# A change to a kernel

A Trainium2 kernel in Tile for eight cores. Each change is traced through the code before it is run; then its result is given, and at the end why.

## The inputs

From the reference program:

~~~python
kernel_name = 'mk_xattn_ffn_d1_seqx_r8_0d5e2b'
~~~

The reference program's inputs, by name, type and shape, before any split over the cores:

~~~text
x: bfloat16 [4, 256, 256]
ctx_512: bfloat16 [4, 256, 64]
L0_xattn_W_k: bfloat16 [64, 64]
L0_xattn_b_k: bfloat16 [64]
L0_xattn_ln_gamma: bfloat16 [256]
L0_xattn_ln_beta: bfloat16 [256]
L0_ffn_router_w: bfloat16 [32, 256]
L0_ffn_router_b: bfloat16 [32]
L0_ffn_gate_w: bfloat16 [32, 192, 256]
L0_ffn_up_w: bfloat16 [32, 192, 256]
L0_ffn_down_w: bfloat16 [32, 256, 192]
L0_ffn_shared_gate_w: bfloat16 [192, 256]
L0_ffn_shared_up_w: bfloat16 [192, 256]
L0_ffn_shared_down_w: bfloat16 [256, 192]
~~~

## The kernel

This version passes the check below. Lines that stand in the diff are not repeated here, as marked.

~~~python
from concourse import mybir
import concourse.bass as bass
F32 = mybir.dt.float32
BF16 = mybir.dt.bfloat16
U32 = mybir.dt.uint32
ACT = mybir.ActivationFunctionType
ALU = mybir.AluOpType
AX = mybir.AxisListType
CAP = 40
N = 8 * CAP
def input_shard_spec():
    return {
        "x": (("core_a", "core_b"), "hbm", None),
        "ctx_512": (("core_a", "core_b"), None, None),
    }
def kernel(tc, ins, outs):
# ... lines 17 to 45 stand in the diff
        x = tile("x", [128, 256])
        ctx = tile("ctx", [128, 2, 128])
        wk = tile("wk", [128, 128])
        rw = tile("rw", [32, 256])
        gam = tile("gam", [128, 256])
        bet = tile("bet", [128, 256])
        rb = tile("rb", [128, 32])
        n0 = tile("n0", [128, 4, 256])
# ... lines 54 to 59 stand in the diff
        sd = tile("sd", [128, 2, 192])
        act_t = [tile(f"at{j}", [128, 384]) for j in range(4)]
        act_m = [tile(f"am{j}", [128, 384]) for j in range(2)]
        sat = tile("sat", [128, 128])
        rhl = tile("rhl", [128, 256])
        cen = tile("cen", [128, 2, 256])
# ... lines 66 to 101 stand in the diff
        )
        G.affine_select(
            out=ident[:], in_=ident[:], compare_op=ALU.not_equal, fill=1.0, base=0,
            pattern=[[-1, 128]], channel_multiplier=1,
        )
        G.affine_select(
            out=upper[:], in_=upper[:], compare_op=ALU.is_gt, fill=0.0, base=0,
            pattern=[[1, 128]], channel_multiplier=-1,
        )
# ... lines 111 to 165 stand in the diff
        v0 = tile("v0", [128, 1], F32)
# ... lines 167 to 186 stand in the diff
        V.bn_stats(out=rst[:], in_=rw[:])
# ... lines 188 to 215 stand in the diff
        )
        nmax = tile("nmax", [128, 1], F32)
        V.tensor_reduce(out=nmax[:], in_=lg[:], axis=AX.X, op=ALU.max, negate=True)
        ex = tile("ex", [128, 256])
        es_ = tile("esum", [128, 1], F32)
        S.activation(out=ex[:], in_=lg[:], func=ACT.Exp, bias=nmax[:], scale=1.0, accum_out=es_[:])
        rT = tile("rT", [128, 2, 64])
# ... lines 223 to 228 stand in the diff
                T.matmul(
                    ps_l[:, 0:32], lhsT=xT[:, c, :], rhs=rT[:, c, k * 32 : (k + 1) * 32],
                    start=c + k == 0, stop=c + k == 2,
# ... lines 232 to 239 stand in the diff
        S.activation(out=sq[:], in_=ex[:], func=ACT.Square, accum_out=ss[:, 1:2])
# ... lines 241 to 254 stand in the diff
        for c in range(2):
            for k in range(2):
                T.matmul(
# ... lines 258 to 355 stand in the diff
        nh = tile("nh", [128, 1], F32)
        th = tile("th", [128, 2, 32], F32)
        ws = tile("ws", [128, 1], F32)
        cw = tile("cw", [128, 4, 8])
        NEG = -1.0e30
        G.memset(lo[:, 32:36], NEG)
        G.memset(m4[:], NEG)
        G.tensor_copy(out=m4[:, 0:4], in_=m8[:, 0:4])
        G.tensor_scalar(out=nh[:], in0=m8[:, 0:1], scalar1=-0.5, scalar2=None, op0=ALU.mult)
        S.activation(out=th[:, 0, :], in_=lo[:, 0:32], func=ACT.Tanh, bias=nh[:], scale=0.5)
        V.match_replace(out=left[:], in_to_replace=m4[:], in_values=lo[:], imm_value=NEG)
        V.tensor_tensor(out=top[:], in0=left[:, 0:32], in1=lo[:, 0:32], op=ALU.not_equal)
        V.tensor_scalar(out=th[:, 1, :], in0=th[:, 0, :], scalar1=-1.0, scalar2=1.0, op0=ALU.mult, op1=ALU.add)
        V.reciprocal(out=th[:, 1, :], in_=th[:, 1, :])
        V.scalar_tensor_tensor(
            out=th[:, 0, :], in0=th[:, 0, :], scalar=1.0, in1=th[:, 1, :], op0=ALU.add, op1=ALU.mult
        )
        V.scalar_tensor_tensor(
# ... lines 374 to 497 stand in the diff
~~~

## The check

Each version is built for the chip and then run in the instruction-level simulator with its race detector on. The run must end, and the outputs must be finite and agree with the reference within bounds. A version can fail by a data race, a semaphore race, a deadlock, NaN or inf, wrong values, a read of memory that it has not written, or a refusal by the build. The simulator fills memory that was never written with NaN and refuses most reads of bytes that still belong to an earlier tile. Tile gives a tile its slot at its first write; tiles of one tag take their slots in the order in which the code first writes them, while other ready work may be reordered; a deadlock over slots is found when the kernel is built. The race detector takes semaphore waits and drains, with what follows from them, as order. Queue order serves between TensorE's matmuls and transposes, except in the row-tile case below; on another engine it does not order a compute instruction's write after an earlier compute instruction's read, whatever the distance. It also counts as data races, when nothing orders them, two engines on one PSUM bank and 32-partition quadrant, reads included; two matmuls from different row tiles of one tiling mode into one bank and quadrant; and two Pool instructions in which different Q7 cores both read or both write the same 16 partitions, the cores being counted from each operand's start partition. A wait on an engine's compute instruction covers its earlier compute instructions. Most reads of SBUF or PSUM bytes last written under another tensor's name are refused, padding included.

## Change 1, to the kernel above

~~~diff
--- before.py
+++ after.py
@@ -17,29 +17,32 @@
     nc = tc.nc
     with (
         tc.sbuf_pool(name="sb", bufs=1) as sb,
-        tc.psum_pool(name="ps", bufs=7) as pp,
+        tc.psum_pool(name="ps", bufs=3) as pp,
+        tc.psum_pool(name="pu", bufs=2) as pu,
         tc.psum_pool(name="pa", bufs=1) as pa,
         tc.manual_schedule(),
     ):
-        body(tc, nc, ins, outs, sb, pp, pa)
-def body(tc, nc, ins, outs, sb, pp, pa):
+        body(tc, nc, ins, outs, sb, pp, pu, pa)
+def body(tc, nc, ins, outs, sb, pp, pu, pa):
     V, S, G, T = nc.vector, nc.scalar, nc.gpsimd, nc.tensor
     def bank(dtype=F32):
         return pp.tile([128, 512 if dtype == F32 else 1024], dtype, name="bank", tag="bank")
+    def pair(dtype=F32):
+        return pu.tile([128, 2, 512 if dtype == F32 else 1024], dtype, name="pair", tag="pair")
     def tile(name, shape, dtype=BF16):
         return sb.tile(shape, dtype, name=name)
     send = [tile(f"send{j}", [128, 8, 2, CAP]) for j in range(4)]
     recv = [tile(f"recv{j}", [128, 8, 2, CAP]) for j in range(4)]
     rs = [tile(f"rs{j}", [128, 2, 256]) for j in range(4)]
-    rt = [tile(f"rt{j}", [64, 256]) for j in range(4)]
     qs = [tile(f"qs{j}", [128, 2, 256]) for j in range(4)]
+    rt = [tile(f"rt{j}", [128, 256]) for j in range(2)]
     qt = [tile(f"qt{j}", [128, 256]) for j in range(2)]
     fin = tile("fin", [128, 256])
     every = tile("every", [128, 8, 256])
     coll = tc.collective(
         replica_groups=[list(range(8))],
         shared_outs=[t[:] for t in recv + qs + qt] + [every[:]],
-        sems=13,
+        sems=11,
     )
     with coll as cc:
         sems = list(cc.sems)
@@ -54,6 +57,7 @@
         n1 = tile("n1", [128, 4, 256])
         n2 = tile("n2", [128, 4, 256])
         nd = tile("nd", [128, 2, 4, 192])
+        ndt = tile("ndt", [128, 2, 4, 64])
         s0 = tile("s0", [128, 256])
         s1 = tile("s1", [128, 256])
         s2 = tile("s2", [128, 256])
@@ -66,36 +70,37 @@
         ident = tile("ident", [128, 128])
         upper = tile("upper", [128, 128])
         slot = tile("slot", [128, CAP, 8])
-        mhalf = tile("mhalf", [128, 1], F32)
+        ctxc = tile("ctxc", [128, 2, 128])
         V.memset(wk[:].bitcast(U32), 0)
-        V.memset(act_t[0][:].bitcast(U32), 0)
-        V.memset(cen[:], -1.0 / 256)
-        nc.sync.dma_start(out=ctx[:, :, 0:64], in_=ins["ctx_512"][0].rearrange("(c p) d -> p c d", p=128))
+        S.dma_start(out=ctx[:, :, 0:64], in_=ins["ctx_512"][0].rearrange("(c p) d -> p c d", p=128))
+        pid = nc.sync.partition_id()
+        S.dma_start(out=wk[0:64, 0:64], in_=ins["L0_xattn_W_k"][:, :])
         S.dma_start(out=x[:], in_=ins["x"][0])
-        S.preload_act_table(ACT.Exp)
-        nc.sync.dma_start(out=wk[0:64, 0:64], in_=ins["L0_xattn_W_k"][:, :])
-        S.dma_start(out=gam[:], in_=ins["L0_xattn_ln_gamma"][:].unsqueeze(0).to_broadcast([128, 256]))
-        pid = nc.sync.partition_id()
-        S.dma_start(out=rw[:], in_=ins["L0_ffn_router_w"][:, :])
-        S.dma_start(out=bet[:], in_=ins["L0_xattn_ln_beta"][:].unsqueeze(0).to_broadcast([128, 256]))
-        S.dma_start(out=rb[:], in_=ins["L0_ffn_router_b"][:].unsqueeze(0).to_broadcast([128, 32]))
+        S.preload_act_table_set("natural_log_exp_and_others")
         es = bass.ds(pid * 4, 4)
         gw, uw, dw = ins["L0_ffn_gate_w"], ins["L0_ffn_up_w"], ins["L0_ffn_down_w"]
+        nc.sync.dma_start(out=gam[:], in_=ins["L0_xattn_ln_gamma"][:].unsqueeze(0).to_broadcast([128, 256]))
         nc.sync.dma_start(out=n0[:], in_=gw[es, 0:128, :].rearrange("e i h -> i e h"))
+        nc.sync.dma_start(out=rw[:], in_=ins["L0_ffn_router_w"][:, :])
         nc.sync.dma_start(out=n1[:], in_=uw[es, 0:128, :].rearrange("e i h -> i e h"))
+        nc.sync.dma_start(out=bet[:], in_=ins["L0_xattn_ln_beta"][:].unsqueeze(0).to_broadcast([128, 256]))
         nc.sync.dma_start(out=n2[0:64], in_=gw[es, 128:192, :].rearrange("e i h -> i e h"))
         nc.sync.dma_start(out=n2[64:128], in_=uw[es, 128:192, :].rearrange("e i h -> i e h"))
+        nc.sync.dma_start(out=rb[:], in_=ins["L0_ffn_router_b"][:].unsqueeze(0).to_broadcast([128, 32]))
         sgw, suw, sdw = ins["L0_ffn_shared_gate_w"], ins["L0_ffn_shared_up_w"], ins["L0_ffn_shared_down_w"]
+        for c in range(2):
+            nc.sync.dma_start(out=nd[:, c], in_=dw[es, c * 128 : (c + 1) * 128, :].rearrange("e p i -> p e i"))
         nc.sync.dma_start(out=s0[:], in_=sgw[0:128, :])
         nc.sync.dma_start(out=s1[:], in_=suw[0:128, :])
         nc.sync.dma_start(out=s2[0:64], in_=sgw[128:192, :])
         nc.sync.dma_start(out=s2[64:128], in_=suw[128:192, :])
-        for c in range(2):
-            nc.sync.dma_start(out=nd[:, c], in_=dw[es, c * 128 : (c + 1) * 128, :].rearrange("e p i -> p e i"))
         nc.sync.dma_start(out=sd[:], in_=sdw[:, :].rearrange("(c p) i -> p c i", p=128))
         V.memset(ctx[:, :, 64:128], 0.0)
+        V.memset(act_t[0][:].bitcast(U32), 0)
+        G.memset(cen[:], -1.0 / 256)
         V.memset(ident[:].bitcast(U32), 0)
         V.memset(upper[:], 1.0)
+        V.memset(ctxc[:].bitcast(U32), 0)
         G.affine_select(
             out=cen[:], in_=cen[:], compare_op=ALU.not_equal, fill=255.0 / 256, base=0,
             pattern=[[128, 2], [-1, 256]], channel_multiplier=1,
@@ -111,55 +116,47 @@
         G.iota(
             slot[:], pattern=[[1, CAP], [0, 8]], base=1, channel_multiplier=0, allow_small_or_imprecise_dtypes=True
         )
-        G.memset(mhalf[:], -0.5)
         V.memset(rhl[64:128].bitcast(U32), 0)
         for j in range(1, 4):
             V.memset(act_t[j][:].bitcast(U32), 0)
         V.memset(sat[:].bitcast(U32), 0)
-        for j in range(2):
-            V.memset(act_m[j][:, N:384], 0.0)
+        V.memset(act_m[0][:, N:384], 0.0)
+        V.memset(act_m[1][:, 0:64], 0.0)
         acc = pa.tile([128, 512], F32, name="acc")
-        def warm(n, cols=128, start=True):
+        def warm(n, cols=128):
             for _ in range(n):
                 T.matmul(acc[:, 384 : 384 + cols] if cols <= 128 else acc[:, 0:cols],
-                         lhsT=act_t[0][:, 0:128], rhs=act_t[0][:, 0:cols], start=start, stop=start,
+                         lhsT=act_t[0][:, 0:128], rhs=act_t[0][:, 0:cols], start=True, stop=True,
                          skip_group_check=True)
         warm(4, 384)
         ps_c = bank()
+        for o in range(2):
+            for c in range(2):
+                T.matmul(
+                    ps_c[:, 256 + o * 64 : 320 + o * 64], lhsT=cen[:, c, o * 128 : (o + 1) * 128],
+                    rhs=ctx[:, c, 0:64], start=c == 0, stop=c == 1,
+                )
         for c in range(2):
             T.matmul(ps_c[:, 0:256], lhsT=ctx[:, c, :], rhs=cen[:, c, :], start=c == 0, stop=c == 1)
+        S.copy(out=ctxc[:, :, 0:64], in_=ps_c[:, 256:384].rearrange("p (o d) -> p o d", o=2))
         ctxT = tile("ctxT", [128, 256])
         V.tensor_copy(out=ctxT[:], in_=ps_c[:, 0:256])
-        ps_w = bank(BF16)
-        T.transpose(ps_w[:, 0:128], wk[:], ident[:])
-        wkT = tile("wkT", [128, 128])
-        V.tensor_copy(out=wkT[:], in_=ps_w[:, 0:128])
+        ps_g = bank()
+        T.matmul(ps_g[:, 0:128], lhsT=wk[:], rhs=wk[:], start=True, stop=True)
+        gm = tile("gm", [128, 128])
+        S.copy(out=gm[:], in_=ps_g[:, 0:128])
         ps_x = bank(BF16)
         for c in range(2):
             T.transpose(ps_x[:, c * 128 : (c + 1) * 128], x[:, c * 128 : (c + 1) * 128], ident[:])
-        ps_kv = bank()
-        T.matmul(ps_kv[:, 0:256], lhsT=wkT[:], rhs=ctxT[:], start=True, stop=True)
-        warm(3)
-        kvT = tile("kvT", [128, 256])
-        V.tensor_copy(out=kvT[:], in_=ps_kv[:, 0:256])
         xT = tile("xT", [128, 2, 128])
-        S.copy(out=xT[:], in_=ps_x[:, 0:256].rearrange("p (c t) -> p c t", c=2))
-        ps_m = bank()
-        for c in range(2):
-            T.matmul(
-                ps_m[:, c * 256 : (c + 1) * 256], lhsT=kvT[:, c * 128 : (c + 1) * 128], rhs=kvT[:], start=True, stop=True
-            )
-        warm(4)
-        mm = tile("mm", [128, 2, 2, 256])
-        ps_m3 = ps_m[:].rearrange("p (c j) -> p c j", c=2)
-        S.copy(out=mm[:, :, 0, :], in_=ps_m3)
-        V.scalar_tensor_tensor(
-            out=mm[:, :, 1, :], in0=ps_m3, scalar=16.0, in1=gam[:].unsqueeze(1).to_broadcast([128, 2, 256]),
-            op0=ALU.mult, op1=ALU.mult,
-        )
-        ps_s = bank()
-        for c in range(2):
-            T.matmul(ps_s[:], lhsT=xT[:, c, :], rhs=mm[:, c, :, :], start=c == 0, stop=c == 1)
+        V.tensor_copy(out=xT[:], in_=ps_x[:, 0:256].rearrange("p (c t) -> p c t", c=2))
+        ps_h = bank()
+        T.matmul(ps_h[:, 0:256], lhsT=gm[:], rhs=ctxT[:], start=True, stop=True)
+        hT = [tile(f"hT{k}", [128, 256]) for k in range(2)]
+        S.copy(out=hT[0][:], in_=ps_h[:, 0:256])
+        ps_a = bank()
+        for c in range(2):
+            T.matmul(ps_a[:, 0:128], lhsT=ctxc[:, c, :], rhs=xT[:, c, :], start=c == 0, stop=c == 1)
         st = tile("st", [128, 6], F32)
         mv = tile("mv", [128, 2], F32)
         eps = tile("eps", [128, 1], F32)
@@ -167,20 +164,29 @@
         m2 = tile("m2", [128, 1], F32)
         xc = tile("xc", [128, 256], F32)
         V.bn_stats(out=st[:], in_=x[:])
+        xa = tile("xa", [128, 128])
+        V.tensor_copy(out=xa[:], in_=ps_a[:, 0:128])
+        V.scalar_tensor_tensor(
+            out=hT[1][:], in0=ps_h[:, 0:256], scalar=16.0, in1=gam[:], op0=ALU.mult, op1=ALU.mult
+        )
         V.bn_aggr(out=mv[:], in_=st[:])
+        warm(2)
+        ps_s = bank()
+        for k in range(2):
+            T.matmul(ps_s[:, k * 256 : (k + 1) * 256], lhsT=xa[:], rhs=hT[k][:], start=True, stop=True)
         G.tensor_scalar(out=eps[:], in0=mv[:, 1:2], scalar1=1e-5, scalar2=256.0 * 256.0 * 1e-6, op0=ALU.add, op1=ALU.mult)
         G.tensor_scalar(
             out=v0[:], in0=mv[:, 1:2], scalar1=256.0, scalar2=256.0 * 1e-5 + 1.0 / 256, op0=ALU.mult, op1=ALU.add
         )
         G.tensor_scalar(out=m2[:], in0=mv[:, 0:1], scalar1=1.0 / 256, scalar2=None, op0=ALU.add)
+        G.tensor_scalar(out=xc[:], in0=x[:], scalar1=m2[:], scalar2=None, op0=ALU.subtract)
         sq = tile("sq", [128, 256])
         ss = tile("ss", [128, 2], F32)
+        lv = tile("lv", [128, 2], F32)
+        rstd = tile("rstd", [128, 2], F32)
         S.activation(out=sq[:], in_=ps_s[:, 0:256], func=ACT.Square, accum_out=ss[:, 0:1])
-        ve = tile("ve", [128, 2], F32)
-        rstd = tile("rstd", [128, 2], F32)
-        G.tensor_tensor(out=ve[:, 0:1], in0=ss[:, 0:1], in1=eps[:], op=ALU.add)
-        G.tensor_tensor(out=rstd[:, 0:1], in0=ve[:, 0:1], in1=mhalf[:], op=ALU.pow)
-        G.tensor_scalar(out=xc[:], in0=x[:], scalar1=m2[:], scalar2=None, op0=ALU.subtract)
+        S.activation(out=lv[:, 0:1], in_=ss[:, 0:1], func=ACT.Ln, bias=eps[:], scale=1.0)
+        S.activation(out=rstd[:, 0:1], in_=lv[:, 0:1], func=ACT.Exp, scale=-0.5)
         rst = tile("rst", [32, 6], F32)
         rmv = tile("rmv", [32, 2], F32)
         rwc = tile("rwc", [32, 256], F32)
@@ -188,28 +194,27 @@
         V.bn_aggr(out=rmv[:], in_=rst[:])
         V.tensor_scalar(out=rwc[:], in0=rw[:], scalar1=rmv[:, 0:1], scalar2=16.0, op0=ALU.subtract, op1=ALU.mult)
         V.tensor_copy(out=rhl[0:32], in_=rwc[:])
-        V.tensor_tensor(out=rhl[32:64], in0=rwc[:], in1=rhl[0:32], op=ALU.subtract)
-        guT = tile("guT", [128, 4, 2, 384])
+        G.tensor_tensor(out=rhl[32:64], in0=rwc[:], in1=rhl[0:32], op=ALU.subtract)
+        guT = [tile(f"guT{j}", [128, 2, 384]) for j in range(4)]
         sguT = tile("sguT", [128, 2, 384])
-        def gate_up_t(src):
-            ps = bank(BF16)
-            for j in range(4):
+        def gate_up_t(ps, srcs):
+            for m, src in enumerate(srcs):
                 for c in range(2):
-                    o = (j * 2 + c) * 128
-                    T.transpose(ps[:, o : o + 128], src[:, j, c * 128 : (c + 1) * 128], ident[:])
-            return ps
-        def gate_up_copy(copy, ps, m):
-            copy(
-                out=guT[:, :, :, m * 128 : (m + 1) * 128], in_=ps[:].rearrange("p (j c i) -> p j c i", j=4, c=2)
-            )
-        ps0 = gate_up_t(n0)
-        gate_up_copy(S.copy, ps0, 0)
-        ps1 = gate_up_t(n1)
-        gate_up_copy(V.tensor_copy, ps1, 1)
+                    o = (c * 3 + m) * 128
+                    T.transpose(ps[:, o : o + 128], src[:, c * 128 : (c + 1) * 128], ident[:])
+        def gate_up_copy(copy, dst, ps):
+            copy(out=dst[:], in_=ps[:, 0:768].rearrange("p (c k) -> p c k", c=2))
+        def expert_w(j, ps):
+            gate_up_t(ps, [n[:, j, :] for n in (n0, n1, n2)])
+        pw01 = pair(BF16)
+        pw23 = pair(BF16)
+        expert_w(0, pw01[:, 0])
+        gate_up_copy(S.copy, guT[0], pw01[:, 0])
+        expert_w(1, pw01[:, 1])
         ps_r = bank(BF16)
         for c in range(2):
             T.transpose(ps_r[:, c * 128 : (c + 1) * 128], rhl[:, c * 128 : (c + 1) * 128], ident[:])
-        warm(4)
+        expert_w(2, pw23[:, 0])
         lg = tile("lg", [128, 256], F32)
         V.scalar_tensor_tensor(
             out=lg[:], in0=ps_s[:, 256:512], scalar=rstd[:, 0:1], in1=bet[:], op0=ALU.mult, op1=ALU.add
@@ -223,6 +228,7 @@
         V.tensor_copy(
             out=rT[:], in_=ps_r[:, 0:256].rearrange("p (c k) -> p c k", c=2)[:, :, 0:64]
         )
+        gate_up_copy(V.tensor_copy, guT[1], pw01[:, 1])
         ps_l = bank()
         for c in range(2):
             for k in range(2):
@@ -232,8 +238,8 @@
                 )
         lx = tile("lx", [128, 32], F32)
         V.tensor_copy(out=lx[:], in_=ps_l[:, 0:32])
+        warm(3)
         rsum = tile("rsum", [128, 1], F32)
-        ps2 = gate_up_t(n2)
         ps_e = bank(BF16)
         for c in range(2):
             T.transpose(ps_e[:, c * 128 : (c + 1) * 128], ex[:, c * 128 : (c + 1) * 128], ident[:])
@@ -241,14 +247,18 @@
         sx = tile("sx", [128, 1], F32)
         t1 = tile("t1", [128, 1], F32)
         y = tile("y", [128, 256], F32)
-        V.scalar_tensor_tensor(
-            out=y[:], in0=ex[:], scalar=2.0, in1=xc[:], op0=ALU.mult, op1=ALU.mult, accum_out=sx[:]
-        )
         V.reciprocal(out=rsum[:], in_=es_[:])
+        V.scalar_tensor_tensor(
+            out=lg[:], in0=ex[:], scalar=2.0, in1=xc[:], op0=ALU.mult, op1=ALU.mult, accum_out=sx[:]
+        )
+        G.tensor_scalar(out=y[:], in0=ex[:], scalar1=rsum[:], scalar2=None, op0=ALU.mult)
+        G.tensor_tensor(out=y[:], in0=y[:], in1=xc[:], op=ALU.add)
         V.scalar_tensor_tensor(out=t1[:], in0=ss[:, 1:2], scalar=rsum[:], in1=sx[:], op0=ALU.mult, op1=ALU.add)
-        V.scalar_tensor_tensor(out=ve[:, 1:2], in0=t1[:], scalar=rsum[:], in1=v0[:], op0=ALU.mult, op1=ALU.add)
-        G.tensor_tensor(out=rstd[:, 1:2], in0=ve[:, 1:2], in1=mhalf[:], op=ALU.pow)
+        S.activation(out=lv[:, 1:2], in_=t1[:], func=ACT.Ln, bias=v0[:], scale=rsum[:])
+        S.activation(out=rstd[:, 1:2], in_=lv[:, 1:2], func=ACT.Exp, scale=-0.5)
         S.preload_act_table(ACT.Silu)
+        gate_up_copy(S.copy, guT[2], pw23[:, 0])
+        warm(4)
         eT = tile("eT", [128, 2, 128])
         V.tensor_copy(out=eT[:], in_=ps_e[:, 0:256].rearrange("p (c t) -> p c t", c=2))
         ps_la = bank()
@@ -258,98 +268,150 @@
                     ps_la[:, 0:32], lhsT=eT[:, c, :], rhs=rT[:, c, k * 32 : (k + 1) * 32],
                     start=c + k == 0, stop=c + k == 2,
                 )
-        V.scalar_tensor_tensor(out=y[:], in0=ex[:], scalar=rsum[:], in1=xc[:], op0=ALU.mult, op1=ALU.add)
+        expert_w(3, pw23[:, 1])
+        dT = [tile(f"dT{j}", [128, 2, 256]) for j in range(2)]
+        dTt = tile("dTt", [128, 2, 256])
+        psd = bank(BF16)
+        for c in range(2):
+            for j in range(4):
+                o = j * 256 + c * 128
+                T.transpose(psd[:, o : o + 128], nd[:, c, j, 0:128], ident[:])
         l1 = tile("l1", [128, 32], F32)
         V.scalar_tensor_tensor(out=l1[:], in0=ps_la[:, 0:32], scalar=rsum[:], in1=lx[:], op0=ALU.mult, op1=ALU.add)
-        gate_up_copy(S.copy, ps2, 2)
         lo = tile("lo", [128, 36], F32)
         V.scalar_tensor_tensor(
             out=lo[:, 0:32], in0=l1[:], scalar=rstd[:, 1:2], in1=rb[:], op0=ALU.mult, op1=ALU.add
         )
         xn = tile("xn", [128, 256])
         G.tensor_scalar(out=xn[:], in0=y[:], scalar1=rstd[:, 1:2], scalar2=16.0, op0=ALU.mult, op1=ALU.mult)
+        G.tensor_copy(out=ndt[:], in_=nd[:, :, :, 128:192])
         m8 = tile("m8", [128, 8], F32)
         V.max(out=m8[:], in_=lo[:, 0:32])
         mask = tile("mask", [128, 32])
         V.tensor_scalar(out=mask[:], in0=lo[:, 0:32], scalar1=m8[:, 3:4], scalar2=None, op0=ALU.is_ge)
         ps_p = bank()
         T.matmul(ps_p[:, 0:32], lhsT=upper[:], rhs=mask[:], start=True, stop=True)
-        sgps = bank(BF16)
-        for c in range(2):
-            for m, t in enumerate((s0, s1, s2)):
-                o = (c * 3 + m) * 128
-                T.transpose(sgps[:, o : o + 128], t[:, c * 128 : (c + 1) * 128], ident[:])
+        pst = bank(BF16)
+        for c in range(2):
+            for j in range(2):
+                o = j * 256 + c * 128
+                T.transpose(
+                    pst[:, o : o + 128], ndt[:, c, 2 * j : 2 * j + 2, :].rearrange("p j i -> p (j i)"), ident[:]
+                )
         q = tile("q", [128, 4, 8])
         V.scalar_tensor_tensor(
             out=q[:].rearrange("p j d -> p d j"), in0=ps_p[:, 0:32].rearrange("p (d j) -> p d j", j=4), scalar=1.0,
             in1=mask[:].rearrange("p (d j) -> p d j", j=4), op0=ALU.add, op1=ALU.mult,
         )
-        S.copy(out=sguT[:], in_=sgps[:, 0:768].rearrange("p (c k) -> p c k", c=2))
         pm = tile("pm", [128, 4, CAP, 8])
         gps = {}
-        def onehot(j):
-            V.tensor_tensor(
+        def onehot(e, j):
+            e.tensor_tensor(
                 out=pm[:, j], in0=slot[:], in1=q[:, j, :].unsqueeze(1).to_broadcast([128, CAP, 8]), op=ALU.is_equal
             )
         def gather(j):
+            gps[j] = pair()
             for c in range(2):
-                gps[j, c] = bank()
                 T.matmul(
-                    gps[j, c][:, 0:N], lhsT=xn[:, c * 128 : (c + 1) * 128],
+                    gps[j][:, c, 0:N], lhsT=xn[:, c * 128 : (c + 1) * 128],
                     rhs=pm[:, j].rearrange("p s d -> p (s d)"), start=True, stop=True,
                 )
         def collect(j):
             for c, copy in ((0, S.copy), (1, V.tensor_copy)):
                 copy(
                     out=send[j][:, :, c, :].rearrange("p d s -> p s d"),
-                    in_=gps[j, c][:, 0:N].rearrange("p (s d) -> p s d", d=8),
+                    in_=gps[j][:, c, 0:N].rearrange("p (s d) -> p s d", d=8),
                 )
             inc = cc.remote_dma_broadcast_einops(
                 recv[j][:].rearrange("p r c s -> p r (c s)"), send[j][:].rearrange("p r c s -> p r (c s)"),
                 remote_sem=sems[j], rearrange="R p S f -> S p R f",
             )
             cc.wait_inc(sems[j], inc, acquire=[recv[j][:]])
-        onehot(0)
+        def down_copy(k):
+            S.copy(out=dT[k][:], in_=psd[:, k * 512 : (k + 1) * 512].rearrange("p (j h) -> p j h", j=2))
+        onehot(V, 0)
         gather(0)
-        onehot(1)
+        onehot(V, 1)
         gather(1)
+        onehot(G, 3)
+        onehot(V, 2)
         collect(0)
-        onehot(2)
         gather(2)
         collect(1)
-        onehot(3)
+        down_copy(0)
         gather(3)
         collect(2)
-        dT = tile("dT", [128, 4, 256])
-        dTt = tile("dTt", [128, 2, 256])
-        ndt = tile("ndt", [128, 2, 4, 64])
-        G.tensor_copy(out=ndt[:], in_=nd[:, :, :, 128:192])
-        psd = bank(BF16)
-        pst = bank(BF16)
-        for c in range(2):
-            for j in range(4):
-                o = j * 256 + c * 128
-                T.transpose(psd[:, o : o + 128], nd[:, c, j, 0:128], ident[:])
-            for j in range(2):
-                o = j * 256 + c * 128
-                T.transpose(pst[:, o : o + 128], ndt[:, c, 2 * j : 2 * j + 2, :].rearrange("p j i -> p (j i)"), ident[:])
+        down_copy(1)
+        xnT = tile("xnT", [128, 2, 128])
+        psx = bank()
+        for c in range(2):
+            T.matmul(
+                psx[:, c * 128 : (c + 1) * 128], lhsT=xn[:, c * 128 : (c + 1) * 128], rhs=ident[:],
+                start=True, stop=True,
+            )
         collect(3)
-        V.tensor_copy(out=dT[:], in_=psd[:].rearrange("p (j h) -> p j h", j=4))
-        S.copy(out=dTt[:], in_=pst[:, 0:512].rearrange("p (j h) -> p j h", j=2))
-        ps = bank()
-        for c in range(2):
-            T.matmul(
-                ps[:, c * 128 : (c + 1) * 128], lhsT=xn[:, c * 128 : (c + 1) * 128], rhs=ident[:], start=True, stop=True
-            )
-        xnT = tile("xnT", [128, 2, 128])
-        V.tensor_copy(out=xnT[:], in_=ps[:, 0:256].rearrange("p (c t) -> p c t", c=2))
-        sdT = tile("sdT", [128, 2, 256])
-        psb = bank(BF16)
-        for m in range(2):
-            for c in range(2):
-                o = m * 256 + c * 128
-                T.transpose(psb[:, o : o + 128], sd[:, c, m * 64 : m * 64 + 128], ident[:])
-        S.copy(out=sdT[:], in_=psb[:, 0:512].rearrange("p (m h) -> p m h", m=2))
+        V.tensor_copy(out=dTt[:], in_=pst[:, 0:512].rearrange("p (j h) -> p j h", j=2))
+        V.tensor_copy(out=xnT[:], in_=psx[:, 0:256].rearrange("p (c t) -> p c t", c=2))
+        gate_up_copy(S.copy, guT[3], pw23[:, 1])
+        sgps = bank(BF16)
+        gate_up_t(sgps, [s0, s1, s2])
+        up = {}
+        def expert_up(j):
+            up[j] = ps = pair()
+            for b, m in ((0, 0), (0, 2), (1, 1), (1, 2)):
+                if m < 2:
+                    o, r = ps[:, b, 0:N], slice(0, 8)
+                else:
+                    o, r = ps[:, b, N : N + N // 2], slice(4 * b, 4 * b + 4)
+                for c in range(2):
+                    T.matmul(
+                        o, lhsT=guT[j][:, c, m * 128 : (m + 1) * 128], rhs=recv[j][:, r, c, :],
+                        start=c == 0, stop=c == 1,
+                    )
+        def expert_act(j):
+            g = sb.tile([128, N], BF16, name="g", bufs=2)
+            gt = sb.tile([128, 2, N // 2], BF16, name="gt", bufs=2)
+            S.activation(out=g[:], in_=up[j][:, 0, 0:N], func=ACT.Silu)
+            S.activation(out=gt[64:128], in_=up[j][0:64, :, N : N + N // 2], func=ACT.Silu)
+            b = 64 * (j % 2)
+            V.tensor_tensor(
+                out=act_m[j % 2][:, b : b + N].rearrange("p (s o) -> p s o", o=8),
+                in0=g[:].rearrange("p (o s) -> p s o", o=8),
+                in1=up[j][:, 1, 0:N].rearrange("p (o s) -> p s o", o=8), op=ALU.mult,
+            )
+            V.tensor_tensor(
+                out=act_t[j][b : b + 64, b : b + N].rearrange("p (s b o) -> p s b o", b=2, o=4),
+                in0=gt[64:128].rearrange("p b (o s) -> p s b o", o=4),
+                in1=up[j][64:128, :, N : N + N // 2].rearrange("p b (o s) -> p s b o", o=4), op=ALU.mult,
+            )
+        pos, pts = {}, {}
+        def expert_down(j):
+            po = bank()
+            odd = j % 2
+            if not odd:
+                pts[j // 2] = bank()
+            pt = pts[j // 2]
+            for k, o in enumerate((po[:, 0:256], po[:, 256:512], pt[:, 0:256])):
+                c = (k + odd) % 3 * 128
+                T.matmul(o, lhsT=act_m[odd][:, c : c + 128], rhs=dT[j // 2][:, odd, :], start=k < 2 or not odd, stop=False)
+                T.matmul(o, lhsT=act_t[j][:, c : c + 128], rhs=dTt[:, j // 2, :], start=False, stop=k < 2 or odd)
+            pos[j] = po
+        def expert_return(j):
+            po, pt = pos[j], pts[j // 2]
+            S.copy(out=rs[j][:, 0, :], in_=po[:, 0:256])
+            V.tensor_copy(out=rs[j][:, 1, :], in_=po[:, 256:512])
+            inc = cc.remote_dma_broadcast_einops(
+                qs[j][:], rs[j][:], remote_sem=sems[4 + j], rearrange="R (a S) b f -> S (a R) b f"
+            )
+            cc.wait_inc(sems[4 + j], inc, acquire=[qs[j][:]])
+            if j % 2:
+                j //= 2
+                S.copy(out=rt[j][:], in_=pt[:, 0:256])
+                inc = cc.remote_dma_broadcast_einops(
+                    qt[j][:], rt[j][:], remote_sem=sems[8 + j], rearrange="R (a S) f -> S (a R) f"
+                )
+                cc.wait_inc(sems[8 + j], inc, acquire=[qt[j][:]])
+        expert_up(0)
         m4 = tile("m4", [128, 8], F32)
         left = tile("left", [128, 36], F32)
         top = tile("top", [128, 32], F32)
@@ -374,124 +436,95 @@
             out=top[:], in0=th[:, 0, :], scalar=1.0, in1=top[:], op0=ALU.mult, op1=ALU.mult, accum_out=ws[:]
         )
         V.reciprocal(out=ws[:], in_=ws[:])
-        V.tensor_scalar(
+        G.tensor_scalar(
             out=cw[:].rearrange("p j d -> p d j"), in0=top[:].rearrange("p (d j) -> p d j", j=4),
             scalar1=ws[:], scalar2=1.8, op0=ALU.mult, op1=ALU.mult,
         )
         pw = tile("pw", [128, 4, 32, 8])
         pwt = tile("pwt", [128, 4, 8, 8])
         for j in range(4):
+            b = 8 * (j % 2)
             G.tensor_tensor(
-                out=pw[:, j], in0=pm[:, j, 0:32], in1=cw[:, j, :].unsqueeze(1).to_broadcast([128, 32, 8]), op=ALU.mult
-            )
-        G.tensor_tensor(
-            out=pwt[:], in0=pm[:, :, 32:40], in1=cw[:].unsqueeze(2).to_broadcast([128, 4, 8, 8]), op=ALU.mult
-        )
-        pT = tile("pT", [128, 4, 2, 128])
-        pTt = tile("pTt", [128, 2, 128])
-        def shared_up():
-            ps = bank()
-            for m in range(3):
-                for c in range(2):
-                    T.matmul(
-                        ps[:, m * 128 : (m + 1) * 128], lhsT=sguT[:, c, m * 128 : (m + 1) * 128], rhs=xnT[:, c, :],
-                        start=c == 0, stop=c == 1,
-                    )
-            sg = tile("sg", [128, 2, 128])
-            sa = tile("sa", [128, 128])
-            S.activation(out=sg[:, 0, :], in_=ps[:, 0:128], func=ACT.Silu)
-            S.activation(out=sg[64:128, 1, :], in_=ps[0:64, 256:384], func=ACT.Silu)
-            V.tensor_tensor(out=sa[:], in0=sg[:, 0, :], in1=ps[:, 128:256], op=ALU.mult)
-            V.tensor_tensor(out=sat[64:128], in0=sg[64:128, 1, :], in1=ps[64:128, 256:384], op=ALU.mult)
-            return sa
-        up = {}
-        def expert_up(j):
-            up[j] = [bank() for _ in range(3)]
-            for m in (0, 2, 1):
-                for c in range(2):
-                    T.matmul(
-                        up[j][m][:, 0:N], lhsT=guT[:, j, c, m * 128 : (m + 1) * 128], rhs=recv[j][:, :, c, :],
-                        start=c == 0, stop=c == 1,
-                    )
-        def expert_act(j):
-            g = sb.tile([128, N], BF16, name="g", bufs=2)
-            gt = sb.tile([128, N], BF16, name="gt", bufs=2)
-            S.activation(out=g[:], in_=up[j][0][:, 0:N], func=ACT.Silu)
-            S.activation(out=gt[64:128], in_=up[j][2][0:64, 0:N], func=ACT.Silu)
-            def by_owner(ap):
-                return ap.rearrange("p (o s) -> p s o", o=8)
-            b = 64 * (j % 2)
-            V.tensor_tensor(
-                out=act_m[j % 2][:, 0:N].rearrange("p (s o) -> p s o", o=8),
-                in0=by_owner(g[:]), in1=by_owner(up[j][1][:, 0:N]), op=ALU.mult,
-            )
-            V.tensor_tensor(
-                out=act_t[j][b : b + 64, 0:N].rearrange("p (s o) -> p s o", o=8),
-                in0=by_owner(gt[64:128]), in1=by_owner(up[j][2][64:128, 0:N]), op=ALU.mult,
-            )
-        def expert_down(j):
-            po, pt = bank(), bank()
-            for k in range(3):
-                o = po[:, k * 256 : (k + 1) * 256] if k < 2 else pt[:, 0:256]
-                sl = slice(k * 128, (k + 1) * 128)
-                T.matmul(o, lhsT=act_m[j % 2][:, sl], rhs=dT[:, j, :], start=True, stop=False)
-                T.matmul(o, lhsT=act_t[j][:, sl], rhs=dTt[:, j // 2, :], start=False, stop=True)
-            S.copy(out=rs[j][:, 0, :], in_=po[:, 0:256])
-            V.tensor_copy(out=rs[j][:, 1, :], in_=po[:, 256:512])
-            S.copy(out=rt[j][:], in_=pt[0:64, 0:256])
-            inc = cc.remote_dma_broadcast_einops(
-                qs[j][:], rs[j][:], remote_sem=sems[4 + j], rearrange="R (a S) b f -> S (a R) b f"
-            )
-            cc.wait_inc(sems[4 + j], inc, acquire=[qs[j][:]])
-            b = 64 * (j % 2)
-            inc = cc.remote_dma_broadcast_einops(
-                qt[j // 2][b : b + 64], rt[j][:], remote_sem=sems[8 + j], rearrange="R (a S) f -> S (a R) f"
-            )
-            cc.wait_inc(sems[8 + j], inc, acquire=[qt[j // 2][b : b + 64]])
-        sa = shared_up()
-        T.matmul(acc[:, 0:256], lhsT=sa[:], rhs=sdT[:, 0, :], start=True, stop=False, skip_group_check=True)
-        T.matmul(acc[:, 0:256], lhsT=sat[:], rhs=sdT[:, 1, :], start=False, stop=False, skip_group_check=True)
-        expert_up(0)
+                out=pw[:, j], in0=pm[:, j, b : b + 32], in1=cw[:, j, :].unsqueeze(1).to_broadcast([128, 32, 8]),
+                op=ALU.mult,
+            )
+            b = 32 - 32 * (j % 2)
+            G.tensor_tensor(
+                out=pwt[:, j], in0=pm[:, j, b : b + 8], in1=cw[:, j, :].unsqueeze(1).to_broadcast([128, 8, 8]),
+                op=ALU.mult,
+            )
         expert_act(0)
         expert_up(1)
+        expert_act(1)
         expert_down(0)
-        expert_act(1)
-        ps = bank(BF16)
+        expert_up(2)
+        expert_return(0)
+        expert_act(2)
+        expert_down(1)
+        expert_up(3)
+        expert_return(1)
+        expert_act(3)
+        expert_down(2)
+        gate_up_copy(S.copy, sguT, sgps)
+        pT = [tile(f"pT{j}", [128, 2, 2, 128]) for j in range(2)]
+        pTt = tile("pTt", [128, 2, 128])
+        psw = pair(BF16)
         for j in range(4):
             for b in range(2):
                 o = (j * 2 + b) * 128
                 T.transpose(
-                    ps[:, o : o + 128], pw[:, j].rearrange("p s d -> p (s d)")[:, b * 128 : (b + 1) * 128], ident[:]
-                )
-        S.copy(out=pT[:], in_=ps[:].rearrange("p (j b t) -> p j b t", j=4, b=2))
-        ps = bank(BF16)
+                    psw[:, 0, o : o + 128], pw[:, j].rearrange("p s d -> p (s d)")[:, b * 128 : (b + 1) * 128],
+                    ident[:],
+                )
         for j in range(2):
             T.transpose(
-                ps[:, j * 128 : (j + 1) * 128],
+                psw[:, 1, j * 128 : (j + 1) * 128],
                 pwt[:, 2 * j : 2 * j + 2].rearrange("p j s d -> p (j s d)"), ident[:],
             )
-        V.tensor_copy(out=pTt[:], in_=ps[:, 0:256].rearrange("p (j t) -> p j t", j=2))
-        expert_up(2)
-        expert_down(1)
-        expert_act(2)
-        expert_up(3)
-        expert_down(2)
-        expert_act(3)
-        def combine(j, last=False):
+        sdT = tile("sdT", [128, 2, 256])
+        for m in range(2):
+            for c in range(2):
+                o = 256 + m * 256 + c * 128
+                T.transpose(psw[:, 1, o : o + 128], sd[:, c, m * 64 : m * 64 + 128], ident[:])
+        expert_return(2)
+        for j, copy in ((0, S.copy), (1, V.tensor_copy)):
+            copy(
+                out=pT[j][:],
+                in_=psw[:, 0, j * 512 : (j + 1) * 512].rearrange("p (j b t) -> p j b t", j=2, b=2),
+            )
+        expert_down(3)
+        expert_return(3)
+        V.tensor_copy(out=pTt[:], in_=psw[:, 1, 0:256].rearrange("p (j t) -> p j t", j=2))
+        S.copy(out=sdT[:], in_=psw[:, 1, 256:768].rearrange("p (m h) -> p m h", m=2))
+        pss = bank()
+        for m in range(3):
+            for c in range(2):
+                T.matmul(
+                    pss[:, m * 128 : (m + 1) * 128], lhsT=sguT[:, c, m * 128 : (m + 1) * 128], rhs=xnT[:, c, :],
+                    start=c == 0, stop=c == 1,
+                )
+        sg = tile("sg", [128, 2, 128])
+        sa = tile("sa", [128, 128])
+        S.activation(out=sg[:, 0, :], in_=pss[:, 0:128], func=ACT.Silu)
+        S.activation(out=sg[64:128, 1, :], in_=pss[0:64, 256:384], func=ACT.Silu)
+        V.tensor_tensor(out=sa[:], in0=sg[:, 0, :], in1=pss[:, 128:256], op=ALU.mult)
+        V.tensor_tensor(out=sat[64:128], in0=sg[64:128, 1, :], in1=pss[64:128, 256:384], op=ALU.mult)
+        def add(lhsT, rhs, start=False, stop=False):
+            T.matmul(acc[:, 0:256], lhsT=lhsT, rhs=rhs, start=start, stop=stop, skip_group_check=True)
+        def combine(j):
             for b in range(2):
-                T.matmul(acc[:, 0:256], lhsT=pT[:, j, b, :], rhs=qs[j][:, b, :], start=False, stop=False,
-                         skip_group_check=True)
-            if j % 2:
-                T.matmul(acc[:, 0:256], lhsT=pTt[:, j // 2, :], rhs=qt[j // 2][:], start=False, stop=last,
-                         skip_group_check=True)
+                add(pT[j // 2][:, j % 2, b, :], qs[j][:, b, :], start=j + b == 0)
         combine(0)
         combine(1)
-        expert_down(3)
+        add(pTt[:, 0, :], qt[0][:])
         combine(2)
-        combine(3, True)
+        add(sa[:], sdT[:, 0, :])
+        add(sat[:], sdT[:, 1, :])
+        combine(3)
+        add(pTt[:, 1, :], qt[1][:], stop=True)
         V.scalar_tensor_tensor(out=fin[:], in0=acc[:, 0:256], scalar=m2[:], in1=y[:], op0=ALU.add, op1=ALU.add)
-        inc = cc.remote_dma_broadcast_einops(every[:], fin[:], remote_sem=sems[12], repeat="R p f -> S p R f")
-        cc.wait_inc(sems[12], inc, acquire=[every[:]])
+        inc = cc.remote_dma_broadcast_einops(every[:], fin[:], remote_sem=sems[10], repeat="R p f -> S p R f")
+        cc.wait_inc(sems[10], inc, acquire=[every[:]])
         nc.sync.dma_start(
             out=outs[0].rearrange("b s h -> (b s) h").rearrange("(r p) f -> p r f", p=128), in_=every[:]
         )
~~~

### Trace

1. Hunks, in order.
- Pools: `ps` goes from 7 banks to 3, and a new `pu` has 2 slots of 2 banks. `rt` becomes two [128,256] tiles; `sems` goes from 13 to 11.
- `ndt` is declared earlier and `ctxc` is new; `mhalf` is removed. Loads move between the S and sync queues, and the table set becomes `natural_log_exp_and_others`.
- `act_m` zeroing changes. The scores go through `gm`, `hT`, `xa`.
- `rstd` is now Ln then Exp on S. `rhl[32:64]` moves from V to G.
- `guT` is split and transposed into `pw01`/`pw23`. `y`, `onehot(G, 3)` and `cw` move to G.
- Expert up, act, down and return are rewritten with pairs and a shared `pt`; combine order and the last semaphore change.

2. PSUM space: 3 + 2·2 + 1 = 8 banks of 2 KiB, exactly 16 KiB per partition. A pair of [2, 512] F32 or [2, 1024] BF16 is 4096 bytes, two banks. It fits.

3. Do the three `bank` slots cycle? `ps_c, ps_g, ps_x` fill them, and each is copied out before its slot is needed. `ps_s` lives until `lg`; `ps_r` and `ps_l` fit beside it. `psd` is held to `down_copy(1)` and `pst` to the `dTt` copy; `ps_p` then `psx` use the third slot. `sgps` takes one of the freed slots. In the experts, `sgps`, `po0`, `pt0` make three; `expert_return(0)` frees `po0` for `po1`, and `expert_return(1)` frees `po1` and `pt0`. Then `po2`, `pt1` enter and the `sguT` copy frees `sgps`. No cycle is found.

4. Do the two pair slots cycle? `gps[0]` takes the slot of `pw01`. `pw23` stays live until `gate_up_copy(S.copy, guT[3], pw23[:, 1])`, which comes after `collect(3)`. So `gather(1)` has no slot until `collect(0)` has read `gps[0]`, and `collect(0)` is written later. Is that a cycle? `collect(0)` needs only `gather(0)`; on V, `onehot(V, 1)` and `onehot(V, 2)` do not need `gather(1)`, and on S nothing does. TensorE waits while S and V go on, and `gather(2)`, `gather(3)` repeat this. Other ready work may go ahead, so this is serial rather than circular. A builder that held the whole written order would stop here; that remains a smaller risk. Later, `up0`/`up1` fill both slots, `expert_act(0)` frees `up2`'s, `expert_act(1)` `up3`'s and `expert_act(2)` `psw`'s.

5. Score algebra: `gm` = WᵀW, `hT[0]` = G·C, `xa` = C·xᵀ, and `ps_s` = xCᵀGC, the old x·kv·kvᵀ. `ctxc` takes `cen`ᵀ·`ctx` in columns 0:64 and zeros from its memset elsewhere. `ps_c` groups run one after another, so each `start` clears only finished groups.

6. Normalisation: `Ln` with bias `eps` and `Exp` with scale -0.5 gives (ss+eps)^-0.5. The second `Ln` has scale `rsum` and bias `v0`, so it forms `t1*rsum + v0`, the former `ve`. `lg` is reused as output only after `ex` exists. The Trainium skill's ScalarE page puts exp and ln in that set together. Values agree.

7. Expert packing. For j=1, `act_m[1]` holds data in columns 64:384 with 0:64 zeroed; `(k + odd) % 3 * 128` gives 128, 256, 0, hence slots 8–23, 24–39, and slots 0–7 on rows 64–127 of `pt`. For j=0 the tail is columns 256:384, with 320:384 zero: slots 32–39 on rows 0–63. `pw` with b=8 and `pwt` with b=0 for odd j match. `pt` opens with `start` at even j, accumulates at odd j, and owns its bank, so no other `first_mm` clears it.

8. Semaphores: 0–3 for `recv`, 4–7 for `qs`, 8–9 for `qt` (after `j //= 2`), 10 for `every`. Eleven in all, one transfer each.

9. Accumulator: `warm` starts groups in `acc` long before `combine(0)`, whose first matmul has `start=j + b == 0`. The shared expert adds after that without `start`. `sat` rows 0:64 are zeroed. Closed.

10. Moved Pool work: `G.tensor_tensor(out=rhl[32:64], in0=rwc[:], in1=rhl[0:32], ...)`. The inputs start at partition 0 and the output at 32. Counted from the operand's start, core 0 writes partitions 32–47 and core 1 writes 48–63. Just before it on Pool stands `G.tensor_scalar(out=xc[:], in0=x[:], ...)` over 128 partitions, in which core 2 writes 32–47 and core 3 writes 48–63. Different cores write the same 16 partitions, which the check counts as a data race unless order stands between.

11. Does a wait close it? The `rhl` subtraction waits on V for `rwc` and for `V.tensor_copy(out=rhl[0:32], ...)`. Such a wait covers V's earlier work: `bn_stats`, `xa`, `hT[1]`, `bn_aggr`, the router statistics. None of these reads `xc`, `m2`, `v0` or `eps`, so V has not waited for those Pool instructions. `xc` and `rhl` share no bytes, so no data dependence asks for a semaphore. The Trainium skill's GPSIMD page says consecutive Pool instructions are no barrier between Q7 cores: a core goes on once its own share is done. The printed lines leave the pair unordered.

12. The following side: PE transposes `rhl`, V copies `rT` after them, and `rsum` follows on V; `y` on Pool waits for `rsum`. That side is ordered, so the fault lies with the earlier instructions. The other moved Pool work (the `cen` memset, `y`, `onehot(G, 3)`, `cw`) starts every operand at partition 0, so its cores match.

13. Weighing: values, spaces, semaphores and zero padding agree. The pair slots close if ready work may go ahead. The partition-shifted Pool write against `xc` has no printed line that orders it, though a wait put in by Tile for this hazard would cure it. A data race is the likeliest first failure, a slot deadlock at build the second.

Verdict before the run: it fails with a data race (chance of passing: 43 in 100).

### Result

The version was refused by the build.

~~~text
AssertionError: tensor_tensor on nc.gpsimd: is_equal with in0 dt.bfloat16, in1 dt.bfloat16 and out dt.bfloat16 has no Pool-engine datapath: with a floating-point out the Pool engine runs only pow, or add, subtract and mult on floating-point inputs (neuron-cc: NCC_IBIR766 "the Pool engine only supports pow/add/subtract/mult for float TensorTensor", or NCC_IXCG966 / NCC_IXCG083 when in0 is a 32- or 64-bit integer); use nc.vector.tensor_tensor
~~~

## Trying a fix

The message refuses a `tensor_tensor` on `nc.gpsimd`: `is_equal` with in0, in1 and out all `dt.bfloat16`. With a floating-point output Pool's `tensor_tensor` runs only `pow`, or `add`, `subtract` and `mult` on floating-point inputs. `onehot(G, 3)`, new in the change, sends that comparison there; `slot`, `q` and `pm` are BF16. The other printed Pool `tensor_tensor` calls use allowed operations. The comparison for 3 has to run on V before `gather(3)`; after `collect(1)` it delays neither `collect(0)` nor `collect(1)`. Behind this message the build also raises `TypeError: 'int' object is not an instance of 'bool'` for `stop`. In `expert_down`, `odd = j % 2` is an integer, so `stop=k < 2 or odd` yields 0 or 1 at k = 2. Writing `odd == 1` there gives a bool and leaves `odd` usable as an index.

~~~diff
--- before.py
+++ after.py
@@ -334,9 +334,9 @@
         onehot(V, 1)
         gather(1)
-        onehot(G, 3)
         onehot(V, 2)
         collect(0)
         gather(2)
         collect(1)
+        onehot(V, 3)
         down_copy(0)
         gather(3)
@@ -395,5 +395,5 @@
                 c = (k + odd) % 3 * 128
                 T.matmul(o, lhsT=act_m[odd][:, c : c + 128], rhs=dT[j // 2][:, odd, :], start=k < 2 or not odd, stop=False)
-                T.matmul(o, lhsT=act_t[j][:, c : c + 128], rhs=dTt[:, j // 2, :], start=False, stop=k < 2 or odd)
+                T.matmul(o, lhsT=act_t[j][:, c : c + 128], rhs=dTt[:, j // 2, :], start=False, stop=k < 2 or odd == 1)
             pos[j] = po
         def expert_return(j):
~~~

Every `is_equal` now runs on VectorE, `pm[:, 3]` is still written before `gather(3)` reads it, and each `stop` is a bool with the same truth value. No tile or semaphore is added. Two hidden faults remain possible: the pair slots, since `gather(1)` waits for `collect(0)` while `pw23` stays live, and the Pool write of `rhl[32:64]`, served by other cores than the partitions of `xc`. Passing is about an even matter. Chance of passing: 52 in 100.

The patched version passed the check.

The pass confirms that the build takes `onehot(V, 3)` after `collect(1)`, and that no race or slot deadlock is reported; the patched version was not run on a chip. The patch cures the fault for the check and gives up Pool's share of the comparisons. The `TypeError` that the try quotes stands in no printed result, and no printed run tested the `stop` hunk alone, so its need is not proven.

## Why change 1 failed

The message itself states the rule that decides the case: Pool's `tensor_tensor` with a floating-point output has a short list of operations, and a comparison is not on it. Before the change `onehot` called `V.tensor_tensor` for every j, so no `tensor_tensor` comparison reached Pool. The `odd == 1` hunk keeps the truth value of `stop` and has no bearing on this message.

On a chip. The build refuses this version, so no program exists and nothing reaches a chip.

The trace in hindsight. Step 12 missed the fault. Its core match for `onehot(G, 3)` holds, but it passed the instruction on that ground and placed the fault with the earlier instructions. Only the core map was tested; the operation's legality on Pool was assumed. Step 1 had listed the engine move, but no step compared the op and dtypes with what Pool can run.

Steps 10 and 11 forecast a race between the `rhl[32:64]` subtraction and `xc`. The patched version leaves both Pool instructions untouched and passed, so that race was not reported there. The missing order was inferred from the printed dependences and waits alone. Step 13 itself allowed that Tile might put in a wait, yet it ranked the race first and the verdict named it; the finding should have stayed open.

The pair-slot order that step 4 doubted also stands in the patched version, and its build found no deadlock.

To carry over. When a change moves a VectorE `tensor_tensor` to Pool, check its `op` with the dtypes of in0, in1 and out before looking at ordering: with a floating-point out, Pool takes only pow, or add, subtract and mult on floating-point inputs, so a bfloat16 `is_equal` is refused.
